# A change to a kernel

A Trainium2 kernel in raw Bass. Each change is traced through the code before it is run; then its result is given, and at the end why.

## The inputs

The reference program's inputs, by name, type and shape:

~~~text
x: float32 [4, 512, 512]
ctx_1024: float32 [4, 512, 256]
g_xattn: float32 [1]
g_ffn: float32 [1]
L0_xattn_Wq: float32 [128, 256]
L0_xattn_bq: float32 [128]
L0_xattn_Wk: float32 [128, 256]
L0_xattn_bk: float32 [128]
L0_ffn_router_w: float32 [8, 512]
L0_ffn_shared_gate: float32 [352, 512]
L0_ffn_shared_up: float32 [352, 512]
L0_ffn_shared_down: float32 [512, 352]
L0_ffn_w_gate: float32 [8, 352, 512]
L0_ffn_w_up: float32 [8, 352, 512]
L0_ffn_w_down: float32 [8, 512, 352]
~~~

## The kernel

This version passes the check below. Parts that the changes do not touch are left out, as marked.

~~~python
from contextlib import ExitStack
import concourse.bass as bass
from concourse import mybir
ALU = mybir.AluOpType
ACT = mybir.ActivationFunctionType
AX = mybir.AxisListType
F32 = mybir.dt.float32
F32R = mybir.dt.float32r
BF16 = mybir.dt.bfloat16
U32 = mybir.dt.uint32
P = 128
EPS = 1e-5
TAKEN = 1e30
TOP = 2
def at_least(eng, sem, n):
    if n > 0:
        eng.wait_ge(sem, n)
def gated_block(nc, x, xT, ctxT, small, wqk, sguT, sdT, wguT, wdT, out):
    NB, L, N = x.shape
    C = ctxT.shape[1]
    D = wqk.shape[3]
    E = wguT.shape[0]
    I = sdT.shape[0]
    LT, NT, CT = L // P, N // P, C // P
    KI = [P, P, I - 2 * P]
    IT = len(KI)
    TT = NB * LT
    TOK = TT * P
    ROW = N // 2 + 2
    DST, WT = N // 2, N // 2 + 1
    GU = 2 * I + E
    REG = P + TOK
    NE = (TOK * TOP + (P - 1) * E) // P
    SLOTS = 4
    NQ = (NE + 2) // SLOTS + 1
    last_b = NB - 1
    LATE = 1 << 15
    assert E * REG + P <= LATE
    HOT = 7
    ORDER = [IT - 1] + list(range(IT - 1))
    Z_BANK = [2, 3, 4, 5]
    DOWN_BANK = [6, 7, 0, 1]
    LAST_K = IT - 1
    xg = nc.dram_tensor("xg", (E * REG + P, ROW), U32, kind="Internal").ap()
    z = nc.dram_tensor("z", (TOP * TOK + NE * P, N), BF16, kind="Internal").ap()
    with ExitStack() as ctx:
        def sb(name, shape, dt=F32):
            return ctx.enter_context(nc.sbuf_tensor(name, shape, dt))
        def sem(name):
            return ctx.enter_context(nc.semaphore(name))
        bank = [ctx.enter_context(nc.psum_tensor(f"bank{i}", [P, 512], F32)) for i in range(8)]
# ... lines 52 to 68 left out
        tile_no = sb("tile_no", [P, SLOTS * NQ])
# ... lines 70 to 81 left out
        rexp_sb = sb("rexp_sb", [P, LT, E + 1])
        mask = [sb(f"mask{i}", [P, LT, E]) for i in range(TOP)]
        picked = sb("picked", [P, LT, E])
        rv = [sb(f"rv{i}", [P, LT]) for i in range(3)]
# ... lines 86 to 89 left out
        upto = sb("upto", [P, E, LT])
        before = sb("before", [P, E, LT])
        filled = sb("filled", [P, E + 1])
        cwg = sb("cwg", [P, TOP, LT])
        slot = sb("slot", [P, TOP, LT], U32)
        cnt = sb("cnt", [P, E])
        ntile = sb("ntile", [P, E])
        tend = sb("tend", [P, E])
        skip = sb("skip", [P, E])
        ahead = sb("ahead", [P, E])
        etab = sb("etab", [P, SLOTS * (NQ + 1)])
        powers = sb("powers", [P, 2 * SLOTS - 1])
        epack_i = sb("epack_i", [P, NQ], U32)
        erow = sb("erow", [P, NE], U32)
        padr = sb("padr", [P, ROW], U32)
        again = sb("again", [P, NE], U32)
        sent_i = sb("sent_i", [P, SLOTS], U32)
        dest = sb("dest", [P, NE], U32)
        wt = sb("wt", [P, NE], U32)
        late_in = sb("late_in", [P, E - 1])
        late_of = sb("late_of", [P, SLOTS, E - 1])
        late = sb("late", [P, SLOTS])
        late_i = sb("late_i", [P, SLOTS], U32)
        first = sb("first", [P, SLOTS])
        mark = sb("mark", [P, 1])
        warm = sb("warm", [P, 1])
        acc = sb("acc", [P, TT, N])
        KP = NT // 2
        wgu_lo = sb("wgu_lo", [P, KP, E, 2 * I], BF16)
        top = -(-nc.sbuf_base // 32) * 32
        def place(items, start):
            made = []
            for name, shape, dt in items:
                start = -(-start // 32) * 32
                made.append(nc.alloc_sbuf_tensor_at(name, shape, dt, offset=start))
                n = 1
                for d in shape[1:]:
                    n *= d
                start += n * (2 if dt == BF16 else 4)
            assert start <= nc.sbuf_usable_end, (start, nc.sbuf_usable_end)
            return made, start
        rows_at = top
        lnb, logits_at = place(((f"lnb{c}", [P, LT, ROW], U32) for c in range(TOP)), rows_at)
        (lgT,), top = place((("lgT", [P, L], F32),), logits_at)
        (lnT_hi, lnT_lo), lnT_end = place((
            ("lnT_hi", [P, NT, L], F32R), ("lnT_lo", [P, NT, L], F32R)), top)
# ... lines 136 to 143 left out
        (xT_raw, cx, wqk_sb, q_hi, q_lo, k_hi, k_lo, prob, xT_hi, xT_lo, probT_hi, probT_lo, lnr2), _end = place((
            ("xT_raw", [P, NT, L], F32), ("cx", [P, CT, L], F32), ("wqk_sb", [P, CT, 2, D], F32),
            ("q_hi", [P, L], F32R), ("q_lo", [P, L], F32R), ("k_hi", [P, L], F32R), ("k_lo", [P, L], F32R),
            ("prob", [P, LT, L], F32), ("xT_hi", [P, NT, L], F32R), ("xT_lo", [P, NT, L], F32R),
            ("probT_hi", [P, NT, L], F32R), ("probT_lo", [P, NT, L], F32R), ("lnr2", [P, LT, N], F32)), att)
        (sgu_raw,), _ = place((("sgu_raw", [P, NT, GU], F32),), top)
        (sd_raw,), _ = place((("sd_raw", [P, IT, N], F32),), lnT_end)
        held = _end - LT * N * 4
# ... lines 152 to 160 left out
        (xt, xTb, hrow), x_end = place((
            ("xt", [P, SLOTS, ROW], U32), ("xTb", [P, 2, NT, P], BF16), ("hrow", [P, 2, IT * P], BF16)), held)
# ... lines 163 to 166 left out
        assert hTb_end <= top
        (sigc,), sigc_end = place((("sigc", [P, 2, I], F32),), lnT_end - LT * N * 2)
        assert sigc_end <= lnT_end
        (epack, slot_rows, slot_sum, tf, digits, big, big2, limit, over), big_end = place((
            ("epack", [P, NQ], F32), ("slot_rows", [P, SLOTS, NQ], F32), ("slot_sum", [P, SLOTS], F32),
            ("tf", [P, NE], F32),
            ("digits", [P, NQ, 2 * SLOTS - 1], F32),
            ("big", [P, max(NE, TT), E], F32), ("big2", [P, NE, E], F32), ("limit", [P, NE], F32), ("over", [P, NE], F32)),
            held + SLOTS * ROW * 4)
        assert big_end <= _end
        xtb = xt[:].rearrange("p s r -> p (s r)").bitcast(BF16).rearrange("p (s r) -> p s r", s=SLOTS)
        lnb_rows = [v[:].rearrange("p j r -> p (j r)").bitcast(BF16).rearrange("p (j r) -> p j r", j=LT)[:, :, 0:N] for v in lnb]
        def wgu(k, e, lo, n):
            return wgu_lo[:, k, e, lo:lo + n] if k < KP else wgu_hi[:, k - KP, e, lo:lo + n]
# ... lines 181 to 189 left out
        X_IN = [sem(f"x_in{b}") for b in range(NB)]
        def sup_at(b, c):
            return {(last_b, 0): IT * last_b, (last_b - 1, 2): IT * last_b + 1}.get((b, c), IT * b + c + 1)
        def gate_bank(b, c):
            if b == last_b and c == 2:
                return bank[4]
            if b == last_b:
                return bank[2 if c == 1 else 0]
            return bank[0 if c == 1 else 2]
        def up_bank(b, c):
            if b == last_b and c == 2:
                return bank[5]
            return bank[1 if c == 1 or (b == last_b - 1 and c == 2) else 3]
        def down_bank(b, j):
            return bank[DOWN_BANK[j] if b == last_b else 6 + j % 2]
        def lnT(b):
            return (probT_hi, probT_lo) if b == last_b else (lnT_hi, lnT_lo)
        def logit_bank(b):
            return bank[{last_b: 4, last_b - 1: 1}.get(b, 7)]
        def rank_bank(b):
            return bank[{last_b: 5, last_b - 1: 0}.get(b, 6)]
        QK_BANK = 0
        def energy_bank(b, j):
            if b == last_b:
                return bank[j % 2]
            return bank[((4, 5, 6, 7), (2, 3, 4, 5), (2, 3, 0, 1))[b][j]]
        def ln2_bank(b, j):
            return bank[(6, 7, 2, 3)[j]] if b == 0 else turn_bank(False, j)
        turn_bank = lambda first, j: bank[2 + j if first else 4 + j % 2]
        hot = wgu_lo[:, 0, 0, 0:512]
        CONSTS = 18 + 2 * SLOTS - 1
        block = ctx.enter_context(nc.Block())
        @block.sync
        def _(sp):
            def load_x(b):
                sp.dma_start(acc[:, LT * b:LT * (b + 1), :], x[b].rearrange("(j p) n -> p j n", p=P)).then_inc(X_IN[b], 16)
            def load_ctx(b):
                dst, done = (cx1, "ctx1_in") if b == 1 else (cx, "ctx_in")
                sp.dma_start(dst[:], ctxT[b].rearrange("(k p) l -> p k l", p=P)).then_inc(s[done], 16)
            def load_xT(b):
                sp.dma_start(xT_raw[:], xT[b].rearrange("(k p) l -> p k l", p=P)).then_inc(s["xT_in"], 16)
# ... lines 231 to 242 left out
            for e in range(E + 1):
                sp.dma_start(xg[e * REG:e * REG + P, :], padr[:]).then_inc(s["padout"], 16)
            for b in range(1, NB):
                if b == 2:
# ... lines 247 to 251 left out
                load_x(b)
            sp.wait_ge(s["padout"], 16 * (E + 1))
            sp.wait_ge(s["scat"], 16 * TOP * LT * last_b)
            sp.wait_ge(s["late"], 1)
            sp.wait_ge(s["t2"], TT)
            def load_tile(u, slot_, free):
                if free is not None:
                    sp.wait_ge(s["xev"], free)
                row = sp.value_load(erow[0:1, u:u + 1], min_val=0, max_val=E * REG)
                sp.dma_start(xt[:, slot_, :], xg[bass.ds(row, P), :]).then_inc(s_xl[slot_], 16)
            for r in range(SLOTS):
                both = sp.value_load(late_i[0:1, r:r + 1], min_val=LATE, max_val=3 * LATE - 1)
                sp.wait_ge(s["all_rows"], both // LATE)
                row = nc.s_assert_within(both % LATE, 0, E * REG, skip_runtime_bounds_check_because="a row of xg by the table")
                sp.dma_start(xt[:, r, :], xg[bass.ds(row, P), :]).then_inc(s_xl[r], 16)
            sp.wait_ge(s["all_rows"], 2)
            for u in range(SLOTS, NE):
                load_tile(u, u % SLOTS, u - SLOTS + 1)
            zt = z[0:TOP * TOK, :].rearrange("(c t p) n -> c p t n", c=TOP, p=P)
            sp.wait_ge(s["sent"], 1)
# ... lines 272 to 274 left out
            def load_za(b):
                sp.dma_start(za[:, LT * b:LT * (b + 1)], zt[0, :, LT * b:LT * (b + 1)]).then_inc(s_za[b], 16)
            for b in range(last_b):
                load_za(b)
            sp.wait_ge(s["ch"], NE)
            load_za(last_b)
            sp.wait_ge(s["cy"], NE)
            for r in range(SLOTS):
# ... lines 283 to 285 left out
            for t in range(TT):
                if t < LT * last_b:
                    sp.wait_ge(s["comb"], t + 1)
                else:
                    sp.wait_ge(s["shared"], t + 1)
                sp.dma_start(out[t * P:(t + 1) * P, :], acc[:, t, :]).then_inc(s["outd"], 16)
            sp.wait_ge(s["outd"], 16 * TT)
        @block.gpsimd
        def _(pool):
# ... lines 295 to 302 left out
            nc.gpsimd.tensor_copy(identb[:], ident[:]).then_inc(s["const"], 1)
            def iota(t, pattern, base, mult=0):
                nc.gpsimd.iota(t, pattern, base=base, channel_multiplier=mult,
                               allow_small_or_imprecise_dtypes=True).then_inc(s["const"], 1)
            iota(down_idx[:], [[0, LT], [-1, E]], E)
            iota(region0[:], [[REG, E]], P)
            iota(filled[:], [[REG, E + 1]], P)
            nc.gpsimd.memset(less_mean[:], -1.0 / N).then_inc(s["const"], 1)
            iota(part[:], [[0, 1]], 0, 1)
            for i in range(2 * SLOTS - 1):
                nc.gpsimd.memset(powers[:, i:i + 1], float(E ** i)).then_inc(s["const"], 1)
            iota(token[:], [[P, TT]], 0, 1)
            iota(unused_at[:], [[P, NE]], TOP * TOK, 1)
            iota(fill_at[:], [[P, TT]], 0)
            iota(tile_no[:], [[1, SLOTS * NQ]], 0)
            iota(tile_row[:], [[P, NE]], P)
            nc.gpsimd.memset(etab[:], 0.0).then_inc(s["const"], 1)
            nc.gpsimd.memset(reset[:, :, 1:LT], 1.0).then_inc(s["const"], 1)
            nc.gpsimd.memset(reset[:, :, 0:1], 0.0).then_inc(s["const"], 1)
            nc.gpsimd.memset(padr[:], 0).then_inc(s["padrows"], 1)
            nc.gpsimd.memset(mark[:], 0.0).then_inc(s["all_rows"], 1)
            chain = [0]
            def link(ins):
                chain[0] += 1
                ins.then_inc(s["pchain"], 1)
                pool.wait_ge(s["pchain"], chain[0])
            def gate(c):
                return tg[:, c:c + 1].to_broadcast([P, LT])
            def factor1(b):
                pool.wait_ge(s["stat1"], LT * (b + 1))
                link(nc.gpsimd.tensor_scalar(ve[0][:], mv[0][:, :, 1], EPS, None, ALU.add))
                link(nc.gpsimd.tensor_tensor(rs[0][:], ve[0][:], half[:], ALU.pow))
                nc.gpsimd.tensor_tensor(rs[0][:], rs[0][:], gate(0), ALU.mult).then_inc(s["rstd1"], 1)
# ... lines 336 to 345 left out
            def x_low(b):
                pool.wait_ge(s["xThi"], b + 1)
                at_least(pool, s["xmm"], LT * b)
                nc.gpsimd.tensor_tensor(xT_lo[:], xT_raw[:], xT_hi[:].bitcast(F32), ALU.subtract).then_inc(s["xTlo"], 1)
# ... lines 350 to 358 left out
            def down_low():
                for k in range(IT):
                    pool.wait_ge(s["split_hi"], 2 + k)
                    nc.gpsimd.tensor_tensor(sd_lo[0:KI[k], k, :], sd_raw[0:KI[k], k, :], sd_hi[0:KI[k], k, :].bitcast(F32),
                                            ALU.subtract).then_inc(s["split_lo"], 1)
            def hidden_low(b, c):
                n = IT * b + c
                m = KI[ORDER[c]]
                pool.wait_ge(s["hhi"], n + 1)
                nc.gpsimd.tensor_tensor(hT_lo[0:m, ORDER[c], :], sig[0:m, n % 2, :], hT_hi[0:m, ORDER[c], :].bitcast(F32),
                                        ALU.subtract).then_inc(s["hlo"], 1)
            def scatter(b, c):
                pool.wait_ge(s["order"], TOP * (b + 1))
                pool.wait_ge(s["placed"], b + 1)
                pool.wait_ge(s["weight"], b + 1)
                link(nc.gpsimd.tensor_copy(lnb[c][:].bitcast(F32)[:, :, WT], cwg[:, c, :]))
                pool.wait_ge(s[("rowsb", "rowsb2")[c]], b + 1)
                for j in range(LT):
                    nc.gpsimd.indirect_dma_start(
                        out=xg, out_offset=bass.IndirectOffsetOnAxis(ap=slot[:, c, j:j + 1], axis=0),
                        in_=lnb[c][:, j, :], in_offset=None).then_inc(s["scat" if b < last_b else "scat_end"], 16)
            def rows_copy(b):
                pool.wait_ge(s["ln2"], LT * (b + 1))
                if b:
                    pool.wait_ge(s["scat"], 16 * TOP * LT * b)
                nc.gpsimd.tensor_copy(lnb_rows[0], lnr2[:]).then_inc(s["rowsb"], 1)
            for b in range(last_b - 1):
                factors2(b)
# ... lines 387 to 390 left out
                    down_low()
                    pool.wait_ge(s["padout"], 16 * (E + 1))
                if b == 0:
                    pool.wait_ge(s["placed"], 1)
                x_low(b + 1)
                if b == 0:
                    factor1(1)
# ... lines 398 to 423 left out
            def send(u, r):
                pool.wait_ge(s["yev"], u + 1)
                nc.gpsimd.indirect_dma_start(
                    out=z, out_offset=bass.IndirectOffsetOnAxis(ap=dest[:, u:u + 1], axis=0),
                    in_=ysb[:, r, :], in_offset=None).then_inc(s_yd[r], 16)
# ... lines 429 to 431 left out
        def _(pe):
            def turn(src, dst):
                for k in range(NT):
                    mm = pe.transpose(dst[:, k * P:(k + 1) * P], src[:, k * P:(k + 1) * P], ident[:])
                return mm
            def three(dst, a_hi, a_lo, b_hi, b_lo, first, last_):
                pe.matmul(dst, a_lo, b_hi, start=first, stop=False)
                pe.matmul(dst, a_hi, b_lo, start=False, stop=False)
                return pe.matmul(dst, a_hi, b_hi, start=False, stop=last_)
# ... lines 441 to 514 left out
            def rank(b):
                pe.wait_ge(s["pick"], b + 1)
                sel = picked[:].rearrange("p j e -> p (j e)")
                pe.matmul(rank_bank(b)[:, 0:LT * E], tri[:], sel, start=True, stop=True)
                pe.matmul(rank_bank(b)[:, LT * E:2 * LT * E], ones[:], sel, start=True, stop=True).then_inc(s["rank"], 1)
# ... lines 520 to 676 left out
            def experts(q):
                w = pe.value_load(epack_i[0:1, q:q + 1], min_val=0, max_val=E ** (2 * SLOTS - 1) - 1)
                return [(w // E ** i) % E for i in range(2 * SLOTS - 1)]
            def rows_in(u, r, q):
                pe.wait_ge(s_xl[r], 16 * (q + 1))
                at_least(pe, s["xev"], u)
                for k in range(NT):
                    mm = pe.transpose(bankXT[:, k * P:(k + 1) * P], xtb[:, r, k * P:(k + 1) * P], identb[:])
                mm.then_inc(s["cxt"], 1)
            def wide(u, v, e):
                pe.wait_ge(s["xev"], u + 1)
                at_least(pe, s["ch"], u - 1)
                for half_ in range(2):
                    for k in range(NT):
                        mm = pe.matmul(bank[2 * v + half_][:, 0:I], xTb[:, v, k, :], wgu(k, bass.ds(e, 1), half_ * I, I),
                                       start=(k == 0), stop=(k == NT - 1))
                mm.then_inc(s["cgu"], 1)
            def turn_hidden(u, v):
                pe.wait_ge(s["ch"], u + 1)
                at_least(pe, s["cev"], u)
                for k in range(IT):
                    mm = pe.transpose(bankHT[:, k * P:(k + 1) * P], hrow[:, v, k * P:(k + 1) * P], identb[:])
                mm.then_inc(s["ct"], 1)
            def narrow(u, v, e):
                if u == 0:
                    pe.wait_ge(s["shared"], LT * last_b)
                pe.wait_ge(s["cev"], u + 1)
                at_least(pe, s["yev"], u - 1)
                for k in range(IT):
                    mm = pe.matmul(bank[6 + v][:, :], hTb[0:KI[k], v, k, :], wd_sb[0:KI[k], k, bass.ds(e, 1), :],
                                   start=(k == 0), stop=(k == IT - 1))
                mm.then_inc(s["cy"], 1)
            def step(q, r, ids):
                u = SLOTS * q + r
                if 2 <= u <= NE + 1:
                    turn_hidden(u - 2, r % 2)
                if u >= 3:
                    narrow(u - 3, (r - 3) % 2, ids[r])
                if u + 1 < NE:
                    rows_in(u + 1, (r + 1) % SLOTS, q + 1 if r == SLOTS - 1 else q)
                if u < NE:
                    wide(u, r % 2, ids[r + SLOTS - 1])
            pe.wait_ge(s["lgshift"], 2 * NB)
            pe.wait_ge(s["place"], NB)
            rows_in(0, 0, 0)
            down(b, LT - 1)
# ... lines 723 to 774 left out
            def leave(dst, src, done):
                act.copy(dst, src[:, :].rearrange("p (k l) -> p k l", k=NT)).then_inc(s[done], 1)
            def qk(b):
                at_least(act, s["eng"], LT * b)
                for n, (dst, bias) in enumerate(((q_hi, bq_sb), (k_hi, bk_sb))):
                    act.wait_ge(s["proj"], 2 * b + n + 1)
                    act.activation(dst[:], bank[QK_BANK + n][:, :], ACT.Identity, bias=bias).then_inc(s["qhi"], 1)
            def x_high(b):
                act.wait_ge(s["xT_in"], 16 * (b + 1))
                at_least(act, s["xmm"], LT * b)
                act.copy(xT_hi[:], xT_raw[:]).then_inc(s["xThi"], 1)
            def soft(b, j):
                act.wait_ge(s["nmax"], LT * b + j + 1)
                at_least(act, s["tp"], LT * b)
                dst = energy_bank(0, j)[:, :] if b == 0 and j else prob[:, j, :]
                act.activation(dst, energy_bank(b, j)[:, :], ACT.Exp, bias=nmx[:, j:j + 1],
                               accum_out=den[:, j:j + 1]).then_inc(s["expd"], 1)
            def normalise(b, j):
                act.wait_ge(s["rden"], LT * b + j + 1)
                act.activation(prob[:, j, :], prob[:, j, :], ACT.Identity, bias=less_mean[:],
                               scale=rden[:, j:j + 1]).then_inc(s["prb"], 1)
            def rows_again(b):
                act.wait_ge(s["ln2"], LT * (b + 1))
                at_least(act, s["scat"], 16 * TOP * LT * b)
                act.copy(lnb_rows[1], lnr2[:]).then_inc(s["rowsb2"], 1)
            def prob_high(b, j):
                at_least(act, s["xmm"], LT * b)
                act.wait_ge(s["tp"], LT * b + j + 1)
                leave(probT_hi[:, :, j * P:(j + 1) * P], turn_bank(b == 0, j), "probT")
# ... lines 804 to 826 left out
            def logits_out(b):
                m = KI[IT - 1]
                act.wait_ge(s["sup"], sup_at(b, 0))
                at_least(act, s["lgT"], b)
                act.copy(lgT[0:E, :], up_bank(b, 0)[m:m + E, :]).then_inc(s["lgcopy"], 1)
# ... lines 832 to 860 left out
            def choice_exp(b):
                act.wait_ge(s["lgshift"], 2 * (b + 1))
                at_least(act, s["weight"], b)
                act.activation(rexp_sb[:], shifted[:], ACT.Exp).then_inc(s["rexp"], 1)
# ... lines 865 to 944 left out
            def sigmoid(u, v):
                act.wait_ge(s["cgu"], u + 1)
                at_least(act, s["ch"], u - 1)
                act.activation(sigc[:, v, :], bank[2 * v][:, 0:I], ACT.Sigmoid).then_inc(s["csig"], 1)
            def hidden_out(u, v):
                act.wait_ge(s["ct"], u + 1)
                at_least(act, s["cy"], u - 1)
                act.copy(hTb[:, v], bankHT[:, 0:IT * P].rearrange("p (k l) -> p k l", k=IT)).then_inc(s["cev"], 1)
            def step(q, r):
                u = SLOTS * q + r
                if 1 <= u <= NE:
                    sigmoid(u - 1, (r - 1) % 2)
                if 2 <= u <= NE + 1:
                    hidden_out(u - 2, r % 2)
# ... lines 959 to 963 left out
        def _(dve):
            V = nc.vector
            chain = [0]
            def link(ins):
                chain[0] += 1
                ins.then_inc(s["dchain"], 1)
                dve.wait_ge(s["dchain"], chain[0])
            def statistics(rows, n, b, j):
                link(V.bn_stats(out=st[n][:, j, :], in_=rows))
                V.bn_aggr(out=mv[n][:, j, :], in_=st[n][:, j, :]).then_inc(s[f"stat{n + 1}"], 1)
            def variance(b):
                dve.wait_ge(s["stat2"], LT * (b + 1))
                V.tensor_scalar(ve[1][:], mv[1][:, :, 1], EPS, None, ALU.add).then_inc(s["var2"], 1)
            def ln1_stats(b, j):
                dve.wait_ge(X_IN[b], 16)
                statistics(acc[:, LT * b + j, :], 0, b, j)
            def qk_low(b):
                for n, (dst, hi, bias) in enumerate(((q_lo, q_hi, bq_sb), (k_lo, k_hi, bk_sb))):
                    dve.wait_ge(s["qhi"], 2 * b + n + 1)
                    V.scalar_tensor_tensor(out=dst[:], in0=bank[QK_BANK + n][:, :], scalar=bias, in1=hi[:].bitcast(F32),
                                           op0=ALU.add, op1=ALU.subtract).then_inc(s["qlo"], 1)
            def row_max(b, j):
                dve.wait_ge(s["eng"], LT * b + j + 1)
                V.tensor_reduce(nmx[:, j:j + 1], energy_bank(b, j)[:, :], AX.X, ALU.max, negate=True).then_inc(s["nmax"], 1)
            def over_sum(b, j):
                dve.wait_ge(s["expd"], LT * b + j + 1)
                at_least(dve, s["prb"], LT * b)
                V.reciprocal(rden[:, j:j + 1], den[:, j:j + 1]).then_inc(s["rden"], 1)
            def centred(j):
                dve.wait_ge(s["rden"], j + 1)
                dve.wait_ge(s["prb"], j)
                V.tensor_scalar(prob[:, j, :], energy_bank(0, j)[:, :], rden[:, j:j + 1], -1.0 / N, ALU.mult, ALU.add).then_inc(s["prb"], 1)
# ... lines 996 to 1022 left out
            def low(dst, hi, src, b, done_hi, done_lo, j):
                tok = slice(j * P, (j + 1) * P)
                dve.wait_ge(s[done_hi], LT * b + j + 1)
                V.tensor_tensor(dst[:, :, tok], src[:, :].rearrange("p (k l) -> p k l", k=NT),
                                hi[:, :, tok].bitcast(F32), ALU.subtract).then_inc(s[done_lo], 1)
            def prob_low(b, j):
                at_least(dve, s["xmm"], LT * b)
                low(probT_lo, probT_hi, turn_bank(b == 0, j), b, "probT", "probTlo", j)
# ... lines 1031 to 1036 left out
            def over_e(v):
                return v.rearrange("p (j a) -> p j a", a=1).to_broadcast([P, v.shape[1], E])
            def choose(b):
# ... lines 1040 to 1052 left out
                V.tensor_tensor(picked[:], mask[0][:], mask[1][:], ALU.add).then_inc(s["pick"], 1)
                V.tensor_tensor(shifted[:, :, 0:E], lg, over_e(rv[0][:]), ALU.subtract).then_inc(s["lgshift"], 1)
                V.tensor_tensor(shifted[:, :, E], rv[1][:], rv[0][:], ALU.subtract).then_inc(s["lgshift"], 1)
                if b:
                    dve.wait_ge(s["scat"], 16 * TOP * LT * b)
                for c in range(TOP):
                    link(V.tensor_tensor(second[:, c, :], rank_of[:, c, :], rank_of[:, 1 - c, :], ALU.is_lt))
                    V.scalar_tensor_tensor(out=lnb[c][:, :, DST], in0=second[:, c, :], scalar=float(TOK),
                                           in1=token[:, LT * b:LT * (b + 1)], op0=ALU.mult, op1=ALU.add).then_inc(s["order"], 1)
            def weights(b):
                dve.wait_ge(s["rexp"], b + 1)
                link(V.tensor_reduce(rv[0][:], rexp_sb[:, :, 0:E], AX.X, ALU.add))
                link(V.reciprocal(cwg[:, 0, :], rv[0][:]))
                V.tensor_tensor(cwg[:, 1, :], cwg[:, 0, :], rexp_sb[:, :, E], ALU.mult).then_inc(s["weight"], 1)
            def places(b):
                dve.wait_ge(s["rank"], b + 1)
                totals = rank_bank(b)[:, LT * E:2 * LT * E].rearrange("p (j e) -> p e j", e=E)
                link(V.tensor_copy(tot[:], totals))
                flat = lambda v: v[:].rearrange("p e j -> p (e j)")
                link(V.tensor_tensor_scan(flat(upto), flat(reset), flat(tot), 0.0, ALU.mult, ALU.add))
                link(V.tensor_tensor(before[:], upto[:], tot[:], ALU.subtract))
                link(V.tensor_tensor(before[:], before[:],
                                     filled[:, 0:E].rearrange("p (e a) -> p e a", a=1).to_broadcast([P, E, LT]), ALU.add))
                link(V.tensor_tensor(filled[:, 0:E], filled[:, 0:E], upto[:, :, LT - 1], ALU.add))
                V.tensor_tensor(ra[0][:], rank_bank(b)[:, 0:LT * E].rearrange("p (j e) -> p j e", e=E),
                                before[:].rearrange("p e j -> p j e"), ALU.add).then_inc(s["place"], 1)
                dve.wait_ge(s["place"], b + 1)
                for c in range(TOP):
                    link(V.tensor_tensor(ra[2][:], mask[c][:], ra[0][:], ALU.mult))
                    link(V.tensor_reduce(rv[c][:], ra[2][:], AX.X, ALU.add))
                at_least(dve, s["scat"], 16 * TOP * LT * b)
                link(V.tensor_copy(slot[:, 0, :], rv[0][:]))
                V.tensor_copy(slot[:, 1, :], rv[1][:]).then_inc(s["placed"], 1)
            across = lambda v: v[:].rearrange("p (a e) -> p a e", a=1).to_broadcast([P, NE, E])
            start = big[:, 0:NE]
            def tables_tiles():
                link(V.tensor_tensor(cnt[:], filled[:, 0:E], region0[:], ALU.subtract))
                link(V.tensor_tensor(ahead[:], filled[:, 1:E + 1], filled[:, 0:E], ALU.subtract))
                parts = big[:].rearrange("p t e -> p (t e)")[:, 0:E * TT].rearrange("p (e j) -> p e j", e=E)
                link(V.tensor_tensor(parts, cnt[:].rearrange("p (e a) -> p e a", a=1).to_broadcast([P, E, TT]),
                                     fill_at[:].rearrange("p (a j) -> p a j", a=1).to_broadcast([P, E, TT]), ALU.is_gt))
                link(V.tensor_reduce(ntile[:], parts, AX.X, ALU.add))
                link(V.tensor_tensor_scan(tend[:], ones[:, 0:E], ntile[:], 0.0, ALU.mult, ALU.add))
                link(V.tensor_scalar(skip[:], ntile[:], -float(P), float(REG), ALU.mult, ALU.add))
                link(V.tensor_tensor(start, over_e(tile_no[:, 0:NE]), across(tend), ALU.is_ge))
            def tables_limits():
                link(V.tensor_tensor(big2[:], start, across(ahead), ALU.mult))
                link(V.tensor_reduce(limit[:], big2[:], AX.X, ALU.add))
                link(V.tensor_scalar(limit[:], limit[:], filled[:, 0:1], -float(P), ALU.add, ALU.add))
            def tables_rows():
                link(V.tensor_tensor(big2[:], start, across(skip), ALU.mult))
                link(V.tensor_reduce(tf[:], big2[:], AX.X, ALU.add))
                link(V.tensor_tensor(tf[:], tf[:], tile_row[:], ALU.add))
                V.tensor_tensor(erow[:], tf[:], limit[:], ALU.min).then_inc(s["tabs"], 1)
            def tables_late():
                added = upto[:, :, LT - 1]
                link(V.tensor_tensor(over[:], tf[:], limit[:], ALU.subtract))
                link(V.tensor_tensor(first[:], tf[:, 0:SLOTS], limit[:, 0:SLOTS], ALU.min))
                link(V.tensor_tensor(late_in[:], added[:, 1:E], added[:, 0:E - 1], ALU.subtract))
                link(V.tensor_tensor(late_of[:], start[:, 0:SLOTS, 0:E - 1],
                                     late_in[:].rearrange("p (a e) -> p a e", a=1).to_broadcast([P, SLOTS, E - 1]), ALU.mult))
                link(V.tensor_reduce(late[:], late_of[:], AX.X, ALU.add))
                link(V.scalar_tensor_tensor(out=late[:], in0=over[:, 0:SLOTS], scalar=0.0, in1=late[:], op0=ALU.min, op1=ALU.add))
                link(V.tensor_scalar(late[:], late[:], added[:, 0:1], 0.0, ALU.add, ALU.is_gt))
                link(V.scalar_tensor_tensor(out=late[:], in0=late[:], scalar=float(LATE), in1=first[:], op0=ALU.mult, op1=ALU.add))
                V.tensor_scalar(late_i[:], late[:], float(LATE), None, ALU.add).then_inc(s["late"], 1)
            def tables_again():
                link(V.scalar_tensor_tensor(out=again[:], in0=over[:], scalar=part[:], in1=unused_at[:],
                                            op0=ALU.is_gt, op1=ALU.mult))
            def tables_experts():
                link(V.tensor_reduce(tf[:], start, AX.X, ALU.add))
                link(V.tensor_scalar(etab[:, SLOTS:SLOTS + NE], tf[:], float(E - 1), None, ALU.min))
                steps = etab[:].rearrange("p (q r) -> p q r", r=SLOTS)
                mine = powers[:].rearrange("p (a i) -> p a i", a=1)
                V.tensor_tensor(digits[:, :, 0:SLOTS - 1], steps[:, 0:NQ, 1:SLOTS],
                                mine[:, :, 0:SLOTS - 1].to_broadcast([P, NQ, SLOTS - 1]), ALU.mult)
                link(V.tensor_tensor(digits[:, :, SLOTS - 1:], steps[:, 1:NQ + 1, :],
                                     mine[:, :, SLOTS - 1:].to_broadcast([P, NQ, SLOTS]), ALU.mult))
                link(V.tensor_reduce(epack[:], digits[:], AX.X, ALU.add))
                V.tensor_copy(epack_i[:], epack[:]).then_inc(s["packed"], 1)
            def tables_sent():
                link(V.tensor_scalar(slot_rows[:], tile_no[:].rearrange("p (q r) -> p r q", r=SLOTS), tend[:, E - 2:E - 1], None, ALU.is_lt))
                link(V.tensor_reduce(slot_sum[:], slot_rows[:], AX.X, ALU.add))
                V.tensor_scalar(sent_i[:], slot_sum[:], 1.0, 16.0, ALU.max, ALU.mult).then_inc(s["sent"], 1)
            def shared_hidden(b, c):
                n = IT * b + c
                m = KI[ORDER[c]]
                dve.wait_ge(s["sigd"], n + 1)
                dve.wait_ge(s["sup"], sup_at(b, c))
                V.tensor_tensor(sig[0:m, n % 2, :], sig[0:m, n % 2, :], up_bank(b, c)[0:m, :], ALU.mult).then_inc(s["hid"], 1)
            def hidden_low(b, c):
                n = IT * b + c
                k = ORDER[c]
                m = KI[k]
                dve.wait_ge(s["hhi"], n + 1)
                V.tensor_tensor(hT_lo[0:m, k, :], sig[0:m, n % 2, :], hT_hi[0:m, k, :].bitcast(F32),
                                ALU.subtract).then_inc(s["hlo"], 1)
            def shared_out(b, j):
                t = LT * b + j
                dve.wait_ge(s["dm"], t + 1)
                dve.wait_ge(s["base"], t + 1)
                V.scalar_tensor_tensor(out=acc[:, t, :], in0=down_bank(b, j)[:, :], scalar=tg[:, 1:2],
                                       in1=acc[:, t, :], op0=ALU.mult, op1=ALU.add).then_inc(s["shared"], 1)
# ... lines 1156 to 1257 left out
            weights(last_b)
            places(last_b)
            hidden_low(b, 2)
            dve.wait_ge(s["rowsb"], NB)
            dve.wait_ge(s["rowsb2"], NB)
            tables_tiles()
            tables_limits()
            tables_rows()
            tables_late()
            shared_out(b, 0)
            shared_hidden(last_b, 0)
            shared_out(b, 1)
            shared_hidden(last_b, 1)
            tables_again()
            shared_out(b, 2)
            tables_experts()
            tables_sent()
            link(V.memset(hrow[:, :, I:IT * P], 0.0))
            def rows_out(u, r):
                dve.wait_ge(s["cxt"], u + 1)
                at_least(dve, s["cgu"], u - 1)
                V.tensor_tensor(dest[:, u:u + 1], xt[:, r, DST:DST + 1], again[:, u:u + 1], ALU.max)
                V.tensor_copy(wt[:, u:u + 1], xt[:, r, WT:WT + 1])
                V.tensor_copy(xTb[:, r % 2], bankXT[:, 0:N].rearrange("p (k l) -> p k l", k=NT)).then_inc(s["xev"], 1)
            def hidden(u, v):
                dve.wait_ge(s["csig"], u + 1)
                at_least(dve, s["ct"], u - 1)
                V.tensor_tensor(hrow[:, v, 0:I], sigc[:, v, :], bank[2 * v + 1][:, 0:I], ALU.mult).then_inc(s["ch"], 1)
            def result(u, v, slot_, q):
                dve.wait_ge(s["cy"], u + 1)
                at_least(dve, s_yd[slot_], 16 * q)
                if u == 0:
                    dve.wait_ge(s["all_rows"], 2)
                V.tensor_scalar(ysb[:, slot_, :], bank[6 + v][:, :], wt[:, u:u + 1].bitcast(F32), None,
                                ALU.mult).then_inc(s["yev"], 1)
            def step(q, r):
                u = SLOTS * q + r
                if 1 <= u <= NE:
                    hidden(u - 1, (r - 1) % 2)
                if 3 <= u:
                    result(u - 3, (r - 3) % 2, (r - 3) % SLOTS, q if r == 3 else q - 1)
                if u + 1 < NE:
                    rows_out(u + 1, (r + 1) % SLOTS)
            rows_out(0, 0)
            shared_out(b, 3)
            step(0, 0)
            hidden_low(last_b, 0)
            hidden_low(last_b, 1)
            for u in range(1, NE + 3):
                step(u // SLOTS, u % SLOTS)
            def add_routed(t):
                dve.wait_ge(s["zsum"], t + 1)
                dve.wait_ge(s["base"], t + 1)
                V.scalar_tensor_tensor(out=acc[:, t, :], in0=bank[Z_BANK[t % len(Z_BANK)]][:, :], scalar=tg[:, 1:2],
                                       in1=acc[:, t, :], op0=ALU.mult, op1=ALU.add).then_inc(s["comb"], 1)
            shared_hidden(last_b, 2)
            hidden_low(last_b, 2)
# ... lines 1315 to 1318 left out
def kernel(x, ctx_1024, g_xattn, g_ffn, L0_xattn_Wq, L0_xattn_bq, L0_xattn_Wk, L0_xattn_bk, L0_ffn_router_w,
# ... lines 1320 to 1324 left out
    T = lambda a: np.asarray(a).swapaxes(-1, -2)
# ... lines 1326 to 1336 left out
    args = [nc.dram_tensor(n, a.shape, mb.dt.from_np(a.dtype), kind="ExternalInput").ap() for n, a in arrays.items()]
    shape = np.asarray(x).shape
    o = nc.dram_tensor("out", (shape[0] * shape[1], shape[2]), mb.dt.float32, kind="ExternalOutput").ap()
# ... lines 1340 to 1343 left out
~~~

## The check

Each version is built for the chip and then run in the instruction-level simulator with its race detector on. The run must end, and the outputs must be finite and agree with the reference within bounds. A version can fail by a data race, a semaphore race, a deadlock, NaN or inf, wrong values, a read of memory that it has not written, or a refusal by the build. The simulator fills memory that was never written with NaN and refuses most reads of bytes that still belong to an earlier tile.

## Change 1, to the kernel above

~~~diff
--- before.py
+++ after.py
@@ -90,13 +90,10 @@
         upto = sb("upto", [P, E, LT])
         before = sb("before", [P, E, LT])
         filled = sb("filled", [P, E + 1])
-        cwg = sb("cwg", [P, TOP, LT])
         slot = sb("slot", [P, TOP, LT], U32)
         cnt = sb("cnt", [P, E])
         ntile = sb("ntile", [P, E])
         tend = sb("tend", [P, E])
-        skip = sb("skip", [P, E])
-        ahead = sb("ahead", [P, E])
         etab = sb("etab", [P, SLOTS * (NQ + 1)])
         powers = sb("powers", [P, 2 * SLOTS - 1])
         epack_i = sb("epack_i", [P, NQ], U32)
@@ -106,11 +103,10 @@
         sent_i = sb("sent_i", [P, SLOTS], U32)
         dest = sb("dest", [P, NE], U32)
         wt = sb("wt", [P, NE], U32)
-        late_in = sb("late_in", [P, E - 1])
-        late_of = sb("late_of", [P, SLOTS, E - 1])
-        late = sb("late", [P, SLOTS])
+        look = sb("look", [P, 3, E])
+        ahead, skip, late_by = look[:, 0, :], look[:, 1, :], look[:, 2, :]
         late_i = sb("late_i", [P, SLOTS], U32)
-        first = sb("first", [P, SLOTS])
+        tile_row_late = sb("tile_row_late", [P, SLOTS])
         mark = sb("mark", [P, 1])
         warm = sb("warm", [P, 1])
         acc = sb("acc", [P, TT, N])
@@ -167,13 +163,16 @@
         assert hTb_end <= top
         (sigc,), sigc_end = place((("sigc", [P, 2, I], F32),), lnT_end - LT * N * 2)
         assert sigc_end <= lnT_end
-        (epack, slot_rows, slot_sum, tf, digits, big, big2, limit, over), big_end = place((
+        (begun, looked, found, first_row, first_lim, first_over, late, first_of, epack, slot_rows, slot_sum, tf, digits, big, big2, limit, over), big_end = place((
+            ("begun", [P, SLOTS, E], F32), ("looked", [P, 3, SLOTS, E], F32), ("found", [P, 3, SLOTS], F32),
+            ("first_row", [P, SLOTS], F32), ("first_lim", [P, SLOTS], F32), ("first_over", [P, SLOTS], F32),
+            ("late", [P, SLOTS], F32), ("first_of", [P, SLOTS], F32),
             ("epack", [P, NQ], F32), ("slot_rows", [P, SLOTS, NQ], F32), ("slot_sum", [P, SLOTS], F32),
             ("tf", [P, NE], F32),
             ("digits", [P, NQ, 2 * SLOTS - 1], F32),
             ("big", [P, max(NE, TT), E], F32), ("big2", [P, NE, E], F32), ("limit", [P, NE], F32), ("over", [P, NE], F32)),
-            held + SLOTS * ROW * 4)
-        assert big_end <= _end
+            top)
+        assert big_end <= lnT_end - LT * N * 2
         xtb = xt[:].rearrange("p s r -> p (s r)").bitcast(BF16).rearrange("p (s r) -> p s r", s=SLOTS)
         lnb_rows = [v[:].rearrange("p j r -> p (j r)").bitcast(BF16).rearrange("p (j r) -> p j r", j=LT)[:, :, 0:N] for v in lnb]
         def wgu(k, e, lo, n):
@@ -217,7 +216,7 @@
             return bank[(6, 7, 2, 3)[j]] if b == 0 else turn_bank(False, j)
         turn_bank = lambda first, j: bank[2 + j if first else 4 + j % 2]
         hot = wgu_lo[:, 0, 0, 0:512]
-        CONSTS = 18 + 2 * SLOTS - 1
+        CONSTS = 20 + 2 * SLOTS - 1
         block = ctx.enter_context(nc.Block())
         @block.sync
         def _(sp):
@@ -252,6 +251,8 @@
                 load_x(b)
             sp.wait_ge(s["padout"], 16 * (E + 1))
             sp.wait_ge(s["scat"], 16 * TOP * LT * last_b)
+            sp.wait_ge(s["rowsb"], NB)
+            sp.wait_ge(s["rowsb2"], NB)
             sp.wait_ge(s["late"], 1)
             sp.wait_ge(s["t2"], TT)
             def load_tile(u, slot_, free):
@@ -265,6 +266,7 @@
                 row = nc.s_assert_within(both % LATE, 0, E * REG, skip_runtime_bounds_check_because="a row of xg by the table")
                 sp.dma_start(xt[:, r, :], xg[bass.ds(row, P), :]).then_inc(s_xl[r], 16)
             sp.wait_ge(s["all_rows"], 2)
+            sp.wait_ge(s["tabs"], 1)
             for u in range(SLOTS, NE):
                 load_tile(u, u % SLOTS, u - SLOTS + 1)
             zt = z[0:TOP * TOK, :].rearrange("(c t p) n -> c p t n", c=TOP, p=P)
@@ -276,7 +278,7 @@
                 sp.dma_start(za[:, LT * b:LT * (b + 1)], zt[0, :, LT * b:LT * (b + 1)]).then_inc(s_za[b], 16)
             for b in range(last_b):
                 load_za(b)
-            sp.wait_ge(s["ch"], NE)
+            sp.wait_ge(s["cgu"], NE)
             load_za(last_b)
             sp.wait_ge(s["cy"], NE)
             for r in range(SLOTS):
@@ -316,6 +318,8 @@
             iota(fill_at[:], [[P, TT]], 0)
             iota(tile_no[:], [[1, SLOTS * NQ]], 0)
             iota(tile_row[:], [[P, NE]], P)
+            iota(tile_row_late[:], [[P, SLOTS]], P + LATE)
+            nc.gpsimd.memset(look[:, 2, E - 1:E], 0.0).then_inc(s["const"], 1)
             nc.gpsimd.memset(etab[:], 0.0).then_inc(s["const"], 1)
             nc.gpsimd.memset(reset[:, :, 1:LT], 1.0).then_inc(s["const"], 1)
             nc.gpsimd.memset(reset[:, :, 0:1], 0.0).then_inc(s["const"], 1)
@@ -369,9 +373,8 @@
                                         ALU.subtract).then_inc(s["hlo"], 1)
             def scatter(b, c):
                 pool.wait_ge(s["order"], TOP * (b + 1))
-                pool.wait_ge(s["placed"], b + 1)
+                pool.wait_ge(s["placed"], TOP * b + c + 1)
                 pool.wait_ge(s["weight"], b + 1)
-                link(nc.gpsimd.tensor_copy(lnb[c][:].bitcast(F32)[:, :, WT], cwg[:, c, :]))
                 pool.wait_ge(s[("rowsb", "rowsb2")[c]], b + 1)
                 for j in range(LT):
                     nc.gpsimd.indirect_dma_start(
@@ -391,7 +394,7 @@
                     down_low()
                     pool.wait_ge(s["padout"], 16 * (E + 1))
                 if b == 0:
-                    pool.wait_ge(s["placed"], 1)
+                    pool.wait_ge(s["placed"], TOP)
                 x_low(b + 1)
                 if b == 0:
                     factor1(1)
@@ -698,8 +701,8 @@
                     mm = pe.transpose(bankHT[:, k * P:(k + 1) * P], hrow[:, v, k * P:(k + 1) * P], identb[:])
                 mm.then_inc(s["ct"], 1)
             def narrow(u, v, e):
-                if u == 0:
-                    pe.wait_ge(s["shared"], LT * last_b)
+                if u < 2:
+                    pe.wait_ge(s["shared"], LT * last_b - 1 + u)
                 pe.wait_ge(s["cev"], u + 1)
                 at_least(pe, s["yev"], u - 1)
                 for k in range(IT):
@@ -710,7 +713,12 @@
                 u = SLOTS * q + r
                 if 2 <= u <= NE + 1:
                     turn_hidden(u - 2, r % 2)
-                if u >= 3:
+                if u in (2, 3):
+                    wide(u, r % 2, ids[r + SLOTS - 1])
+                    narrow(u - 2, r % 2, ids[r + 1])
+                    rows_in(u + 1, (r + 1) % SLOTS, q + 1 if r == SLOTS - 1 else q)
+                    return
+                if u >= 5:
                     narrow(u - 3, (r - 3) % 2, ids[r])
                 if u + 1 < NE:
                     rows_in(u + 1, (r + 1) % SLOTS, q + 1 if r == SLOTS - 1 else q)
@@ -1059,11 +1067,12 @@
                     link(V.tensor_tensor(second[:, c, :], rank_of[:, c, :], rank_of[:, 1 - c, :], ALU.is_lt))
                     V.scalar_tensor_tensor(out=lnb[c][:, :, DST], in0=second[:, c, :], scalar=float(TOK),
                                            in1=token[:, LT * b:LT * (b + 1)], op0=ALU.mult, op1=ALU.add).then_inc(s["order"], 1)
+            weight_at = [v[:].bitcast(F32)[:, :, WT] for v in lnb]
             def weights(b):
                 dve.wait_ge(s["rexp"], b + 1)
                 link(V.tensor_reduce(rv[0][:], rexp_sb[:, :, 0:E], AX.X, ALU.add))
-                link(V.reciprocal(cwg[:, 0, :], rv[0][:]))
-                V.tensor_tensor(cwg[:, 1, :], cwg[:, 0, :], rexp_sb[:, :, E], ALU.mult).then_inc(s["weight"], 1)
+                link(V.reciprocal(weight_at[0], rv[0][:]))
+                V.tensor_tensor(weight_at[1], weight_at[0], rexp_sb[:, :, E], ALU.mult).then_inc(s["weight"], 1)
             def places(b):
                 dve.wait_ge(s["rank"], b + 1)
                 totals = rank_bank(b)[:, LT * E:2 * LT * E].rearrange("p (j e) -> p e j", e=E)
@@ -1077,24 +1086,37 @@
                 V.tensor_tensor(ra[0][:], rank_bank(b)[:, 0:LT * E].rearrange("p (j e) -> p j e", e=E),
                                 before[:].rearrange("p e j -> p j e"), ALU.add).then_inc(s["place"], 1)
                 dve.wait_ge(s["place"], b + 1)
+                at_least(dve, s["scat"], 16 * TOP * LT * b)
                 for c in range(TOP):
                     link(V.tensor_tensor(ra[2][:], mask[c][:], ra[0][:], ALU.mult))
                     link(V.tensor_reduce(rv[c][:], ra[2][:], AX.X, ALU.add))
-                at_least(dve, s["scat"], 16 * TOP * LT * b)
-                link(V.tensor_copy(slot[:, 0, :], rv[0][:]))
-                V.tensor_copy(slot[:, 1, :], rv[1][:]).then_inc(s["placed"], 1)
-            across = lambda v: v[:].rearrange("p (a e) -> p a e", a=1).to_broadcast([P, NE, E])
+                    V.tensor_copy(slot[:, c, :], rv[c][:]).then_inc(s["placed"], 1)
+            across = lambda v, n=NE: v.rearrange("p (a e) -> p a e", a=1).to_broadcast([P, n, E])
             start = big[:, 0:NE]
             def tables_tiles():
                 link(V.tensor_tensor(cnt[:], filled[:, 0:E], region0[:], ALU.subtract))
-                link(V.tensor_tensor(ahead[:], filled[:, 1:E + 1], filled[:, 0:E], ALU.subtract))
+                link(V.tensor_tensor(ahead, filled[:, 1:E + 1], filled[:, 0:E], ALU.subtract))
                 parts = big[:].rearrange("p t e -> p (t e)")[:, 0:E * TT].rearrange("p (e j) -> p e j", e=E)
                 link(V.tensor_tensor(parts, cnt[:].rearrange("p (e a) -> p e a", a=1).to_broadcast([P, E, TT]),
                                      fill_at[:].rearrange("p (a j) -> p a j", a=1).to_broadcast([P, E, TT]), ALU.is_gt))
                 link(V.tensor_reduce(ntile[:], parts, AX.X, ALU.add))
                 link(V.tensor_tensor_scan(tend[:], ones[:, 0:E], ntile[:], 0.0, ALU.mult, ALU.add))
-                link(V.tensor_scalar(skip[:], ntile[:], -float(P), float(REG), ALU.mult, ALU.add))
-                link(V.tensor_tensor(start, over_e(tile_no[:, 0:NE]), across(tend), ALU.is_ge))
+                link(V.tensor_scalar(skip, ntile[:], -float(P), float(REG), ALU.mult, ALU.add))
+            def tables_first():
+                added = upto[:, :, LT - 1]
+                link(V.tensor_tensor(late_by[:, 0:E - 1], added[:, 1:E], added[:, 0:E - 1], ALU.subtract))
+                link(V.tensor_tensor(begun[:], over_e(tile_no[:, 0:SLOTS]), across(tend[:], SLOTS), ALU.is_ge))
+                link(V.tensor_tensor(looked[:], begun[:].rearrange("p (a t) e -> p a t e", a=1).to_broadcast([P, 3, SLOTS, E]),
+                                     look[:].rearrange("p c (a e) -> p c a e", a=1).to_broadcast([P, 3, SLOTS, E]), ALU.mult))
+                link(V.tensor_reduce(found[:], looked[:], AX.X, ALU.add))
+                link(V.tensor_tensor(first_row[:], found[:, 1, :], tile_row_late[:], ALU.add))
+                link(V.tensor_scalar(first_lim[:], found[:, 0, :], filled[:, 0:1], float(LATE - P), ALU.add, ALU.add))
+                link(V.tensor_tensor(first_over[:], first_row[:], first_lim[:], ALU.subtract))
+                link(V.scalar_tensor_tensor(out=late[:], in0=first_over[:], scalar=0.0, in1=found[:, 2, :], op0=ALU.min, op1=ALU.add))
+                link(V.tensor_scalar(late[:], late[:], added[:, 0:1], 0.0, ALU.add, ALU.is_gt))
+                link(V.tensor_tensor(first_of[:], first_row[:], first_lim[:], ALU.min))
+                V.scalar_tensor_tensor(out=late_i[:], in0=late[:], scalar=float(LATE), in1=first_of[:],
+                                       op0=ALU.mult, op1=ALU.add).then_inc(s["late"], 1)
             def tables_limits():
                 link(V.tensor_tensor(big2[:], start, across(ahead), ALU.mult))
                 link(V.tensor_reduce(limit[:], big2[:], AX.X, ALU.add))
@@ -1104,22 +1126,12 @@
                 link(V.tensor_reduce(tf[:], big2[:], AX.X, ALU.add))
                 link(V.tensor_tensor(tf[:], tf[:], tile_row[:], ALU.add))
                 V.tensor_tensor(erow[:], tf[:], limit[:], ALU.min).then_inc(s["tabs"], 1)
-            def tables_late():
-                added = upto[:, :, LT - 1]
+            def tables_again():
                 link(V.tensor_tensor(over[:], tf[:], limit[:], ALU.subtract))
-                link(V.tensor_tensor(first[:], tf[:, 0:SLOTS], limit[:, 0:SLOTS], ALU.min))
-                link(V.tensor_tensor(late_in[:], added[:, 1:E], added[:, 0:E - 1], ALU.subtract))
-                link(V.tensor_tensor(late_of[:], start[:, 0:SLOTS, 0:E - 1],
-                                     late_in[:].rearrange("p (a e) -> p a e", a=1).to_broadcast([P, SLOTS, E - 1]), ALU.mult))
-                link(V.tensor_reduce(late[:], late_of[:], AX.X, ALU.add))
-                link(V.scalar_tensor_tensor(out=late[:], in0=over[:, 0:SLOTS], scalar=0.0, in1=late[:], op0=ALU.min, op1=ALU.add))
-                link(V.tensor_scalar(late[:], late[:], added[:, 0:1], 0.0, ALU.add, ALU.is_gt))
-                link(V.scalar_tensor_tensor(out=late[:], in0=late[:], scalar=float(LATE), in1=first[:], op0=ALU.mult, op1=ALU.add))
-                V.tensor_scalar(late_i[:], late[:], float(LATE), None, ALU.add).then_inc(s["late"], 1)
-            def tables_again():
                 link(V.scalar_tensor_tensor(out=again[:], in0=over[:], scalar=part[:], in1=unused_at[:],
                                             op0=ALU.is_gt, op1=ALU.mult))
             def tables_experts():
+                link(V.tensor_tensor(start, over_e(tile_no[:, 0:NE]), across(tend[:]), ALU.is_ge))
                 link(V.tensor_reduce(tf[:], start, AX.X, ALU.add))
                 link(V.tensor_scalar(etab[:, SLOTS:SLOTS + NE], tf[:], float(E - 1), None, ALU.min))
                 steps = etab[:].rearrange("p (q r) -> p q r", r=SLOTS)
@@ -1258,26 +1270,15 @@
             weights(last_b)
             places(last_b)
             hidden_low(b, 2)
-            dve.wait_ge(s["rowsb"], NB)
-            dve.wait_ge(s["rowsb2"], NB)
-            tables_tiles()
-            tables_limits()
-            tables_rows()
-            tables_late()
-            shared_out(b, 0)
-            shared_hidden(last_b, 0)
-            shared_out(b, 1)
-            shared_hidden(last_b, 1)
-            tables_again()
-            shared_out(b, 2)
-            tables_experts()
-            tables_sent()
-            link(V.memset(hrow[:, :, I:IT * P], 0.0))
             def rows_out(u, r):
                 dve.wait_ge(s["cxt"], u + 1)
                 at_least(dve, s["cgu"], u - 1)
+                rows_words(u, r)
+                rows_turned(u, r)
+            def rows_words(u, r):
                 V.tensor_tensor(dest[:, u:u + 1], xt[:, r, DST:DST + 1], again[:, u:u + 1], ALU.max)
                 V.tensor_copy(wt[:, u:u + 1], xt[:, r, WT:WT + 1])
+            def rows_turned(u, r):
                 V.tensor_copy(xTb[:, r % 2], bankXT[:, 0:N].rearrange("p (k l) -> p k l", k=NT)).then_inc(s["xev"], 1)
             def hidden(u, v):
                 dve.wait_ge(s["csig"], u + 1)
@@ -1286,8 +1287,6 @@
             def result(u, v, slot_, q):
                 dve.wait_ge(s["cy"], u + 1)
                 at_least(dve, s_yd[slot_], 16 * q)
-                if u == 0:
-                    dve.wait_ge(s["all_rows"], 2)
                 V.tensor_scalar(ysb[:, slot_, :], bank[6 + v][:, :], wt[:, u:u + 1].bitcast(F32), None,
                                 ALU.mult).then_inc(s["yev"], 1)
             def step(q, r):
@@ -1298,13 +1297,38 @@
                     result(u - 3, (r - 3) % 2, (r - 3) % SLOTS, q if r == 3 else q - 1)
                 if u + 1 < NE:
                     rows_out(u + 1, (r + 1) % SLOTS)
-            rows_out(0, 0)
+            def first_rows(u):
+                dve.wait_ge(s["cxt"], u + 1)
+                at_least(dve, s["cgu"], u - 1)
+                rows_turned(u, u)
+            tables_tiles()
+            tables_first()
+            shared_out(b, 0)
+            tables_experts()
+            shared_hidden(last_b, 0)
+            shared_out(b, 1)
+            shared_hidden(last_b, 1)
+            dve.wait_ge(s["rowsb"], NB)
+            dve.wait_ge(s["rowsb2"], NB)
+            link(V.memset(hrow[:, :, I:IT * P], 0.0))
+            first_rows(0)
+            tables_limits()
+            first_rows(1)
+            shared_out(b, 2)
+            first_rows(2)
+            hidden(0, 0)
+            tables_rows()
+            hidden(1, 1)
             shared_out(b, 3)
-            step(0, 0)
+            tables_again()
+            for u in range(3):
+                rows_words(u, u)
+            rows_out(3, 3)
+            tables_sent()
+            for u in range(3, NE + 3):
+                step(u // SLOTS, u % SLOTS)
             hidden_low(last_b, 0)
             hidden_low(last_b, 1)
-            for u in range(1, NE + 3):
-                step(u // SLOTS, u % SLOTS)
             def add_routed(t):
                 dve.wait_ge(s["zsum"], t + 1)
                 dve.wait_ge(s["base"], t + 1)
~~~

### Trace

1. Hunks in order.
- Buffers: `cwg`, `skip`, `ahead`, `late_in`, `late_of`, `late`, `first` go; `look` (three rows) and `tile_row_late` come.
- Table scratch moves from `held + SLOTS * ROW * 4` to `top`, with eight new items.
- `CONSTS` goes from 18 to 20 plus the powers.
- SP: waits on `rowsb`, `rowsb2` and `tabs` are added; `load_za(last_b)` waits `cgu` instead of `ch`.
- Pool: one new iota, one new memset; `scatter` loses its weight copy; `placed` counts TOP per batch.
- PE: `narrow` 0 and 1 come a step earlier, with waits of 11 and 12 on `shared`.
- DVE: `weights` writes into `lnb`; `places` copies slots per choice; `tables_first` is new; `rows_out` is split; the tail is reordered.

2. Constants. The new iota passes through the helper that increments `const`, and the memset of `look[:, 2, E - 1:E]` carries its own increment. That is two more, matching 20. `look` rows 0 and 1 are written in `tables_tiles`, and row 2, columns 0 to E-2, at the head of `tables_first`. All three rows exist before `looked` reads them.

3. Weights. Does `weights(b)` overwrite a word of `lnb` still being scattered? `choose(b)` on the same DVE waits `s["scat"], 16 * TOP * LT * b` before its DST write. The second weight reads `weight_at[0]` after `link`, and the scatter waits `weight >= b + 1`. Row copies touch words 0 to N/2-1, while WT is N/2+1. This closes.

4. `placed`. Batch 0 yields 1 and 2, batch 1 yields 3 and 4. `scatter(b, c)` waits `TOP * b + c + 1`, so 1 then 2 for b = 0. The scat wait now precedes both slot copies. The copy of choice 0 reads `rv[0]`, which choice 1 does not write. Sound.

5. Scratch space. Four energy banks and 512-word rows imply N = L = 512, LT = NT = 4, NB = 4 by the printed bank tables. The region from `top` spans 16384 bytes less 4096, so 12288. With E = 8 assumed, NE = 39 and NQ = 11; the tables need about 4.3 KiB, well short of the limit. Former readers of that memory are the shared matmuls of batch 2 through `lnT(b)`; `hidden_low(b, 2)` waits `hhi`, which follows them. The last batch uses `probT`. Closed as far as printed.

6. Table arithmetic. `first_row` and `first_lim` both carry LATE, so `first_over` cancels it and their minimum supplies the LATE that the old final add gave. `start` is now made in `tables_experts`, before `tables_limits` and `tables_rows` read it, and `tf` is rewritten only after the expert ids have been formed. Values hold.

7. PE order. Step 2 runs turn_hidden(0), wide(2), narrow(0), rows_in(3). Step 3 runs turn_hidden(1), wide(3), narrow(1), rows_in(4). Step 4 has no narrow; step 5 runs narrow(2). The id of tile u-3 is `ids[r]`, so tile u-2 takes `ids[r + 1]`, as written. Bank 6 is freed by `shared_out(b, 2)`, the eleventh increment, and bank 7 by the twelfth. The waits 11 and 12 match.

8. Could DVE and PE block each other? `first_rows(1)` needs cxt 2, from rows_in(1), which needs xev 1. `first_rows(2)` needs cxt 3 and cgu 1, both reachable from steps 0 and 1. `hidden(1, 1)` needs wide(1), which needs xev 2. `rows_out(3, 3)` needs cxt 4, from rows_in(3) after narrow(0), whose shared 11 is already given. No cycle appears in printed lines.

9. xt slots. Before, `rows_out(0, 0)` read the DST and WT words of slot 0 and then turned the tile with the increment of `xev`, so xev 1 meant every reader of slot 0 was finished. Now `first_rows(0)` calls only `rows_turned(0, 0)`, whose `.then_inc(s["xev"], 1)` makes xev 1. The words are read by `rows_words(u, u)` in a later loop: `xt[:, r, DST:DST + 1]` and `xt[:, r, WT:WT + 1]`.
SP runs `load_tile(4, 0, 1)`: it waits `s["xev"], 1`, then issues `sp.dma_start(xt[:, slot_, :], ...)` over the whole ROW of slot 0, both words included. Does another wait hold it back?

10. The waits before that loop are `all_rows` 2 and the new `tabs` 1. `tabs` is incremented at the end of `tables_rows()`. After it DVE still runs `hidden(1, 1)`, `shared_out(b, 3)` and `tables_again()` before `rows_words(0, 0)`. So `tabs` precedes the read and cannot protect it. `all_rows` marks rows arriving in xg, with its final signal in left-out lines; no printed increment of it comes from the word reads. The scatters it covers do not depend on those reads either.
Likewise `load_tile(5, 1, 2)` needs xev 2 and `load_tile(6, 2, 3)` needs xev 3, both given by `first_rows`, before the reads for slots 1 and 2. Only slot 3 goes through the full `rows_out`, and tile 7's wait of xev 4 is sound. Thus three DMA writes are unordered with DVE reads of the same SBUF bytes. The Trainium skill's overview states that engines run independently and synchronise only through semaphores.

11. The effect, if the DMA wins: `dest[:, 0]` and `wt[:, 0]` take tile 4's destination and weight. The pairing is unordered even when timing spares the values.

12. `load_za(last_b)` on `cgu`: `sigmoid(NE - 1)` writes `sigc` after cgu NE and `hidden` reads it. `sigc` starts at `lnT_end - LT * N * 2`, the size of one batch of `za`, which suggests an overlap. The placement of `za` is left out, so this stays a second suspicion.

13. Weighing. The slot race of steps 9 and 10 rests wholly on printed waits, exists on every schedule, and is met before the `za` loads. A race detector should report it ahead of any comparison of values; wrong values are the runner-up. The forecast is a data race on `xt` slots 0 to 2.

Verdict before the run: it fails with a data race (chance of passing: 4 in 100).

### Result

The version failed with a data race.

~~~text
RaceCondition: Single-core race (core 0)
READ(xt_81) without proper synchronization with prior op WRITE(xt_81) that updates xt_in0 to 32, but this READ only waited on xt_in0 >= 16. The prior op is SDMA packets on HWDGE queue of SP (qSPDynamicHW) engines 0,1,2,3,4,5,6,7,8,9,10,11,12,13,14,15 (#31 on engine 0).
Prior Instruction I-241 :  SP DMACopy out=[dt.uint32@xt_81_set:[[1032, 128], [1, 258]], R64[SP_bcreg0_lo:SP_bcreg0_hi]] in=[dt.uint32@xg_set:R[SP_tmp_239][[258, 128], [1, 258]], R64[SP_bcreg0_lo:SP_bcreg0_hi]] queue=qSPDynamicHW mode=Copy oob_is_err=True cce_op=AluOpType.bypass single_packet=False ant_dge_precooked=True  update:S[xt_in0]+=16
Current Instruction I-7164 : DVE TensorTensor wait:S[dchain]>=158 out=[dt.uint32@dest_set:[[39, 128], [1, 1]]] in=[dt.uint32@xt_81_set+256:[[1032, 128], [1, 1]], dt.uint32@again_set:[[39, 128], [1, 1]]] op=AluOpType.max 
~~~

## Trying a fix

Steps 9 and 10 found it: the DVE max into `dest` reads slot 0 of `xt` knowing only `xt_in0` 16, while SP's tile 4 load raises it to 32. Loads 4 to 6 need xev 4. Step 12's `cgu` wait is likely the same slip on `sigc`; `ch` is restored.

~~~diff
--- before.py
+++ after.py
@@ -269,5 +269,5 @@
             sp.wait_ge(s["tabs"], 1)
             for u in range(SLOTS, NE):
-                load_tile(u, u % SLOTS, u - SLOTS + 1)
+                load_tile(u, u % SLOTS, max(u - SLOTS + 1, SLOTS))
             zt = z[0:TOP * TOK, :].rearrange("(c t p) n -> c p t n", c=TOP, p=P)
             sp.wait_ge(s["sent"], 1)
@@ -279,5 +279,5 @@
             for b in range(last_b):
                 load_za(b)
-            sp.wait_ge(s["cgu"], NE)
+            sp.wait_ge(s["ch"], NE)
             load_za(last_b)
             sp.wait_ge(s["cy"], NE)
~~~

The fourth `xev` increment follows `rows_words` 0 to 2 and tile 3's words on DVE, so loads 4 to 7 follow every word read. It needs only tiles 0 to 3, so no cycle arises in printed lines. Waiting for `ch` NE also covers the last `sigc` read. Risks remain in left-out lines: the placement of `ysb`, whose `all_rows` wait went, and the order of the delayed `hidden_low` calls. A pass is more likely than not. Chance of passing: 70 in 100.

The patched version passed the check.

The run confirms that the patched version passes the check (it was not run on a chip). The `xev` bound cures the race: loads 4 to 6 now follow the word reads. It orders more than the race needs, since they also wait for tile 3's words and turn. An increment given after `rows_words` would be tighter. The `ch` hunk guesses at the left-out place of `za`; no run tested it alone, so it is not proven.

## Why change 1 failed

The rule is that a write which reuses a buffer must be ordered, by some wait, after every earlier read of it by another engine; it comes from the message and the Trainium skill's overview, where engines are ordered only by semaphores. A chip could be harmed: tile 4's destination and weight could replace tile 0's (not run).

The trace in hindsight. The forecast was right. Steps 9 and 10 decided it and hold. The message confirms slot 0; slots 1 and 2 follow by the same code but are not named.
Step 5, "about 4.3 KiB": with each item padded to 32 bytes the tables take 4320 bytes, about 4.2 KiB. Its E = 8 is borne out by the 39 columns of `dest`. Its account of the former readers rested partly on left-out lines.
Step 1 omitted the removed `all_rows` wait in `result`; the patched version passes without it.
Step 12's doubt about `load_za(last_b)` on `cgu` rested on an unprinted place for `za`. The runs do not settle it; the patched version waits on `ch` again, so the last `sigc` read is covered wherever `za` lies.

To carry over. When a multi-read step is split and some reads move later, check that the increment which frees the buffer still follows every read, or that another wait of the write that reuses it covers the reads that moved. A wait added elsewhere, like `tabs` here, helps only if its increment comes after those reads.
